# A change to a kernel

A Trainium2 kernel in raw Bass. Each change is traced through the code before it is run; then its result is given, and at the end why.

## The inputs

From the reference program:

~~~python
kernel_name = 'mk_dlrm_tower_d1_rec_r8_5889e6'
~~~

The reference program's inputs, by name, type and shape:

~~~text
dense_ctx: float32 [512, 16]
ids: int32 [512, 32]
tbl_0: float32 [1250, 64]
tbl_1: float32 [1250, 64]
tbl_2: float32 [12500, 64]
tbl_3: float32 [1250, 64]
tbl_4: float32 [12500, 64]
tbl_5: float32 [1250, 64]
tbl_6: float32 [12500, 64]
tbl_7: float32 [1250, 64]
tbl_8: float32 [1000, 64]
tbl_9: float32 [12500, 64]
tbl_10: float32 [125000, 64]
tbl_11: float32 [1250, 64]
tbl_12: float32 [1250, 64]
tbl_13: float32 [12500, 64]
tbl_14: float32 [12500, 64]
tbl_15: float32 [125000, 64]
tbl_16: float32 [1250, 64]
tbl_17: float32 [1000, 64]
tbl_18: float32 [1250, 64]
tbl_19: float32 [125000, 64]
tbl_20: float32 [1250, 64]
tbl_21: float32 [1000, 64]
tbl_22: float32 [1250, 64]
tbl_23: float32 [12500, 64]
tbl_24: float32 [1250, 64]
tbl_25: float32 [1250, 64]
tbl_26: float32 [1250, 64]
tbl_27: float32 [1250, 64]
tbl_28: float32 [1250, 64]
tbl_29: float32 [1250, 64]
tbl_30: float32 [1250, 64]
tbl_31: float32 [1250, 64]
W_top1: float32 [272, 512]
b_top1: float32 [512]
W_top2: float32 [512, 256]
b_top2: float32 [256]
W_top3: float32 [256, 1]
L0_rec_kernel: float32 [64, 496, 64]
L0_rec_W: float32 [256, 496]
L0_rec_b: float32 [256]
~~~

## The kernel

This version passes the check below.

~~~python
from contextlib import ExitStack
import concourse.bass as bass
from concourse import mybir
F32 = mybir.dt.float32
U32 = mybir.dt.uint32
I32 = mybir.dt.int32
ALU = mybir.AluOpType
ACT = mybir.ActivationFunctionType
P = 128
BATCH = 512
FIELDS = 32
EMB = 64
D1 = 256
CTX = 16
H1, H2 = 512, 256
BT = BATCH // P
CHUNKS = FIELDS // 2
SET = 4
FIRST_FIELDS = [8, 17, 21, 26, 27, 28, 29, 30]
ID_ROWS = [(0, slice(8, 18, 9)), (2, slice(21, 22)), (3, slice(26, 31))]
ONE_HOTS = len(FIRST_FIELDS) // 2
PICK = [(8, 10)] * 3 + [(10, 0)] * 5
PICK_ORDER = [(c, r, f) for c in range(ONE_HOTS) for r in range(10) for f in (2 * c, 2 * c + 1) if r < PICK[f][0]]
LAST_PICK = [max(n for n, pick in enumerate(PICK_ORDER) if pick[0] == c) for c in range(ONE_HOTS)]
FIELD = FIRST_FIELDS + [f for f in range(FIELDS) if f not in FIRST_FIELDS]
V_ROWS = 125
PER = 10
RUN = 4
OH_RING = 6
GROUP = []
for c in range(CHUNKS):
    across = [(c, False, [[(i, 2 * c), (i, 2 * c + 1)] for i in (2 * a, 2 * a + 1)]) for a in range(c)]
    within = [(c, True, [[(2 * a + 1, 2 * a), (2 * a + 2, 2 * a + 3)] for a in (c - 3, c - 1)])] if c % SET == SET - 1 else []
    at = (1 - len(GROUP)) % RUN
    GROUP += across[:at] + within + across[at:]
GROUPS = len(GROUP)
NT = 2 * GROUPS
WITHIN = [g for g in range(GROUPS) if GROUP[g][1]]
FIRST_GROUP = [min(g for g in range(GROUPS) if GROUP[g][0] == c) if c else 0 for c in range(CHUNKS)]
BLOCK, BLOCK_OF = [], []
for g, (_, within, tiles) in enumerate(GROUP):
    BLOCK_OF.append(len(BLOCK))
    if within:
        BLOCK.append(((2 * g + 1, (1, ), tiles[1][1][0]), (2 * g, (0, ), tiles[0][0][0])))
        BLOCK.append(((2 * g, (1, ), tiles[0][1][0]), (2 * g + 1, (0, ), tiles[1][0][0])))
    else:
        BLOCK.append(((2 * g, (0, 1), tiles[0][0][0]), (2 * g + 1, (0, 1), tiles[1][0][0])))
BLOCKS = len(BLOCK)
KS = 8
SLICES = BLOCKS // KS
MATRICES = [BLOCK[s * KS + k][half] for s in range(SLICES) for half in range(2) for k in range(KS)]
NM = len(MATRICES)
FIRST_CHUNK = [min(GROUP[g][0] for g in range(GROUPS) if BLOCK_OF[g] >= s * KS) for s in range(SLICES)]
COLS = 4
SLOTS = 16
WINS = -(-NT // (COLS * SLOTS))
REDUCES = NT // COLS
CTX_ROWS = 96
K_EARLY = 4
DMA_ROWS = 112
T_RING = 3
PROD_RING = RUN + 2
G_RING = 8
LEAD = 3
ROWS_RING = 4
FLIGHT = 2
REST = 320
HALF = BATCH // 2
def pair_index(i, j):
    return i * FIELDS - i * (i + 1) // 2 + (j - i - 1)
def reduced_after(g):
    return range(max(0, (g - RUN - 1) // 2), (g - 1) // 2) if g % RUN == 1 else range(0)
def plan():
    steps, chunks = [], 0
    for g in range(GROUPS):
        while chunks < CHUNKS and (chunks < max(2, ONE_HOTS) or g >= FIRST_GROUP[chunks] - min(LEAD, (chunks - 1) // 2)):
            steps.append(("fill", chunks))
            chunks += 1
        steps.append(("group", g))
    return steps
def build(nc, ids, ids_t, iota, pick, tables, kern, w_pairs, b_int, ctx_rows, w_ctx_rows, w1, b1, w2, b2, w3, ident, selector, out):
    steps = plan()
    with ExitStack() as ctx:
        def sb(name, shape, dt=F32):
            return ctx.enter_context(nc.sbuf_tensor(name, shape, dt))
        def sem(name):
            return ctx.enter_context(nc.semaphore(name))
        ids_sb = sb("ids_sb", [P, BT, FIELDS], U32)
        id_rows = sb("id_rows", [2 * ONE_HOTS, BATCH], I32)
        id_rows_f = sb("id_rows_f", [2 * ONE_HOTS, BATCH])
        ids_bc = sb("ids_bc", [V_ROWS, 2 * ONE_HOTS, BATCH])
        iota_sb = sb("iota_sb", list(iota.shape))
        gathered = sb("gathered", [P, G_RING, BT, 2 * EMB])
        x_sb = sb("x_sb", [P, CHUNKS, BATCH])
        own_sb = sb("own_sb", [P, SET // 2, BATCH])
        k_sb = sb("k_sb", [P, BLOCKS, P])
        spare = k_sb[0:V_ROWS, BLOCKS // 2:].rearrange("p g m -> p (g m)")
        one_hot = spare[:, 0:OH_RING * BATCH].rearrange("p (r n) -> p r n", n=BATCH)
        table_sb = spare[:, OH_RING * BATCH:OH_RING * BATCH + 2 * ONE_HOTS * PER * EMB].rearrange(
            "p (f r e) -> p f r e", r=PER, e=EMB)
        prod = sb("prod", [P, PROD_RING, 2, BATCH])
        pair_sums = sb("pair_sums", [P, WINS, BATCH])
        ident_sb = sb("ident_sb", [P, P])
        sel_sb = sb("sel_sb", [P, 2 * 32 - 2])
        w_pairs_sb = sb("w_pairs_sb", [P, WINS, D1])
        ctx_sb = sb("ctx_sb", [P, BATCH])
        w_ctx_sb = sb("w_ctx_sb", [P, H1])
        w1_sb = sb("w1_sb", [P, D1 // P, H1])
        w2_sb = sb("w2_sb", [P, H1 // P, H2])
        w3_sb = sb("w3_sb", [P, H2 // P])
        w3_wide = sb("w3_wide", [P, H2 // P, 32])
        b_int_sb = sb("b_int_sb", [P, D1 // P])
        b1_sb = sb("b1_sb", [P, H1 // P])
        b2_sb = sb("b2_sb", [P, H2 // P])
        y_sb = sb("y_sb", [P, P])
        rest_sb = sb("rest_sb", [P, REST])
        z_sb = own_sb[:, 0:2]
        h1_sb = prod[:, 0:2].rearrange("p a b n -> p (a b) n")
        h2_sb = prod[:, 2]
        t_ps = ctx.enter_context(nc.psum_tensor("t_ps", [P, T_RING, 2, BATCH], F32))
        tp_ps = ctx.enter_context(nc.psum_tensor("tp_ps", [P, BATCH], F32))
        sum_ps = ctx.enter_context(nc.psum_tensor("sum_ps", [P, BATCH], F32))
        ids_ps = [t_ps[0:V_ROWS, f // 2 % T_RING, f % 2, :] for f in range(2 * ONE_HOTS)]
        z_ps = [tp_ps[:], t_ps[:, (GROUPS - 3) % T_RING, 1, :]]
        y_ps = t_ps[:, (GROUPS - 3) % T_RING, 0, 0:P]
        h1_ps = [t_ps[:, g % T_RING, h, :] for g in (GROUPS - 2, GROUPS - 1) for h in range(2)]
        h2_ps = [[bank[:, 0:HALF] for bank in banks] for banks in ((sum_ps, tp_ps), h1_ps[0:2])]
        ids_in = sem("ids_in")
        iota_in = sem("iota_in")
        id_rows_in = sem("id_rows_in")
        id_rows_ready = sem("id_rows_ready")
        ids_spread = sem("ids_spread")
        ids_kept = sem("ids_kept")
        sel_in = sem("sel_in")
        picks_in = [sem(f"picks_in{f}") for f in range(2 * ONE_HOTS)]
        ident_in = sem("ident_in")
        late_in = sem("late_in")
        w3_cleared = sem("w3_cleared")
        w3_ready = sem("w3_ready")
        k_in = [sem(f"k_in{s}") for s in range(SLICES)]
        rows_in = [sem(f"rows_in{r}") for r in range(ROWS_RING)]
        one_hot_ready = sem("one_hot_ready")
        one_hot_used = sem("one_hot_used")
        filled = sem("filled")
        x_ready = sem("x_ready")
        t_ready = sem("t_ready")
        prod_ready = sem("prod_ready")
        prod_used = sem("prod_used")
        window_kept = sem("window_kept")
        z_done = sem("z_done")
        z_kept_a = sem("z_kept_a")
        z_kept_v = sem("z_kept_v")
        h1_done = sem("h1_done")
        h1_kept_a = sem("h1_kept_a")
        h1_kept_v = sem("h1_kept_v")
        h2_done = sem("h2_done")
        h2_kept_a = sem("h2_kept_a")
        h2_kept_v = sem("h2_kept_v")
        y_done = sem("y_done")
        rested = sem("rested")
        y_kept = sem("y_kept")
        stored = sem("stored")
        block = ctx.enter_context(nc.Block())
        LATE = [(w_pairs_sb[:], w_pairs), (w1_sb[:], w1[0:D1].rearrange("(k p) n -> p k n", p=P)),
                (w2_sb[:], w2.rearrange("(k p) n -> p k n", p=P)), (ctx_sb[0:CTX_ROWS], ctx_rows),
                (ctx_sb[CTX_ROWS:CTX_ROWS + CTX], ctx_rows[0:CTX]), (w_ctx_sb[0:CTX_ROWS], w_ctx_rows),
                (w_ctx_sb[CTX_ROWS:CTX_ROWS + CTX], w_ctx_rows[0:CTX]),
                (w3_sb[:], w3), (b_int_sb[:], b_int), (b1_sb[:], b1), (b2_sb[:], b2)]
        n_late = 16 * len(LATE)
        @block.sync
        def _(sp):
            sp.dma_start(ids_sb[:], ids.bitcast(U32).rearrange("(t p) f -> p t f", p=P)).then_inc(ids_in, 16)
            sp.dma_start(ident_sb[:], ident).then_inc(ident_in, 16)
            for f, field in enumerate(FIRST_FIELDS):
                if f == 4:
                    sp.wait_ge(one_hot_ready, OH_RING)
                per = PICK[f][0]
                table = tables[field].rearrange("(p r) e -> p (r e)", r=per)
                for rows in (slice(0, DMA_ROWS), slice(DMA_ROWS, V_ROWS)):
                    sp.dma_start(table_sb[rows, f, 0:per].rearrange("p r e -> p (r e)"), table[rows]).then_inc(picks_in[f], 16)
            sp.dma_start(sel_sb[:], selector).then_inc(sel_in, 16)
            for s in range(SLICES):
                if s == 1:
                    sp.wait_ge(filled, 1)
                if s == 2:
                    sp.wait_ge(filled, ONE_HOTS)
                if s >= K_EARLY:
                    sp.wait_ge(filled, max(ONE_HOTS, FIRST_CHUNK[s] - 3))
                if FIRST_CHUNK[s] >= 9 and FIRST_CHUNK[s - 1] < 9:
                    for dst, src in LATE:
                        sp.dma_start(dst, src).then_inc(late_in, 16)
                for half in range(2):
                    n = (2 * s + half) * KS * P
                    sp.dma_start(k_sb[half * EMB:(half + 1) * EMB, KS * s:KS * (s + 1), :].rearrange("p g m -> p (g m)"),
                                 kern[:, n:n + KS * P]).then_inc(k_in[s], 16)
            sp.wait_ge(y_kept, 1)
            sp.dma_start(out.rearrange("(t n) a -> t (n a)", t=BT), y_sb[::32, :]).then_inc(stored, 16)
            sp.wait_ge(stored, 16)
        @block.gpsimd
        def _(pool):
            pool.memset(w3_wide[:], 0.0).then_inc(w3_cleared, 1)
            pool.wait_ge(ids_in, 16)
            for n in range(CHUNKS - ONE_HOTS):
                if n >= G_RING:
                    pool.wait_ge(filled, n - G_RING + ONE_HOTS + 1)
                for f in range(2):
                    field = FIELD[2 * (n + ONE_HOTS) + f]
                    for t in range(BT):
                        k = (2 * n + f) * BT + t
                        landed = k - FLIGHT
                        if landed >= 0:
                            pool.wait_ge(rows_in[landed % ROWS_RING], 16 * (landed // ROWS_RING + 1))
                        pool.indirect_dma_start(
                            gathered[:, n % G_RING, t, f * EMB:(f + 1) * EMB], None, tables[field],
                            bass.IndirectOffsetOnAxis(ap=ids_sb[:, t, field:field + 1], axis=0),
                        ).then_inc(rows_in[k % ROWS_RING], 16)
                        if k:
                            pool.wait_ge(rested, k)
                        pool.memset(rest_sb[:], 0.0).then_inc(rested, 1)
        @block.tensor
        def _(pe):
            def spread_ids():
                pe.wait_ge(ident_in, 16)
                pe.wait_ge(id_rows_ready, 1)
                for f in range(2 * ONE_HOTS):
                    if f >= 2 * T_RING:
                        pe.wait_ge(ids_kept, f - 2 * T_RING + 1)
                    pe.matmul(ids_ps[f], ident_sb[0:2 * ONE_HOTS, f:f + 1].broadcast_to([2 * ONE_HOTS, V_ROWS]), id_rows_f[:],
                              start=True, stop=True).then_inc(ids_spread, 1)
            def pick_rows(c):
                if c:
                    pe.wait_ge(x_ready, 2 * c)
                for n, (chunk, r, f) in enumerate(PICK_ORDER):
                    if chunk == c:
                        if r == 0:
                            pe.wait_ge(picks_in[f], 32)
                        pe.wait_ge(one_hot_ready, n + 1)
                        half = f % 2 * EMB
                        mm = pe.matmul(tp_ps[half:half + EMB, :], table_sb[:, f, r, :], one_hot[:, n % OH_RING, :],
                                       start=(r == 0), stop=(r == PICK[f][0] - 1))
                        mm.then_inc(filled if n == LAST_PICK[c] else one_hot_used, 1)
            def turn(c):
                n = c - ONE_HOTS
                pe.wait_ge(x_ready, 2 * c)
                for rows in rows_in:
                    pe.wait_ge(rows, 16 * (n + 1) * 2 * BT // ROWS_RING)
                for t in range(BT):
                    mm = pe.transpose(tp_ps[:, t * P:(t + 1) * P], gathered[:, n % G_RING, t], ident_sb[:])
                mm.then_inc(filled, 1)
            def products(g):
                c, within, tiles = GROUP[g]
                k = BLOCK_OF[g]
                for s in range(SLICES):
                    if k <= s * KS < k + 1 + within:
                        pe.wait_ge(k_in[s], 32)
                if g >= T_RING:
                    pe.wait_ge(prod_ready, g - T_RING + 1)
                if g == 0:
                    pe.wait_ge(ids_kept, 2 * ONE_HOTS)
                if g == FIRST_GROUP[c]:
                    pe.wait_ge(x_ready, 2 * (c + 1))
                t = t_ps[:, g % T_RING]
                low, high = slice(0, EMB), slice(EMB, P)
                if not within:
                    a = tiles[0][0][0] // 2
                    pe.matmul(t[:, 0, :], k_sb[low, k, :], x_sb[low, a, :], start=True, stop=True)
                    pe.matmul(t[:, 1, :], k_sb[high, k, :], x_sb[high, a, :], start=True, stop=True).then_inc(t_ready, 1)
                    return
                a = c - SET + 1
                pe.matmul(t[low, 0, :], k_sb[high, k, low], x_sb[high, a, :], start=True, stop=True)
                pe.matmul(t[high, 1, :], k_sb[low, k, high], x_sb[low, a + 3, :], start=True, stop=True)
                for q in reduced_after(g):
                    reduce(q)
                pe.matmul(t[low, 1, :], k_sb[high, k + 1, low], x_sb[high, a + 2, :], start=True, stop=True)
                pe.matmul(t[high, 0, :], k_sb[low, k + 1, high], x_sb[low, a + 1, :], start=True,
                          stop=True).then_inc(t_ready, 1)
            def reduce(q):
                w, k = q // SLOTS, q % SLOTS
                if q == 0:
                    pe.wait_ge(sel_in, 16)
                pe.wait_ge(prod_ready, 2 * q + 2)
                if k == 0 and w >= 1:
                    pe.wait_ge(window_kept, w)
                for j in range(COLS):
                    t = COLS * q + j
                    mm = pe.matmul(sum_ps[32 * j:32 * j + 32, :], sel_sb[:, 30 - 2 * k:62 - 2 * k],
                                   prod[:, (t // 2) % PROD_RING, t % 2, :], start=(k == 0),
                                   stop=(k == SLOTS - 1 or q == REDUCES - 1), tile_position=(0, 32 * j))
                mm.then_inc(prod_used, 1)
            def z_of(m, wins):
                for w in wins:
                    mm = pe.matmul(z_ps[m], w_pairs_sb[:, w, m * P:(m + 1) * P], pair_sums[:, w, :],
                                   start=(w == 0), stop=(w == WINS - 1))
                return mm
            spread_ids()
            for kind, n in steps:
                if kind == "fill":
                    if n < ONE_HOTS:
                        pick_rows(n)
                    else:
                        turn(n)
                else:
                    products(n)
                    for q in reduced_after(n) if n not in WITHIN else ():
                        reduce(q)
            pe.wait_ge(late_in, n_late)
            pe.wait_ge(window_kept, WINS - 1)
            z_of(0, range(WINS - 1))
            pe.wait_ge(prod_ready, GROUPS - 2)
            z_of(1, range(WINS - 1))
            for q in range(REDUCES - RUN // 2, REDUCES):
                reduce(q)
            for n in range(H1 // P):
                rows = slice(32 * n, 32 * n + CTX)
                pe.matmul(h1_ps[n], w_ctx_sb[rows, n * P:(n + 1) * P], ctx_sb[rows, :], start=True, stop=False)
            pe.wait_ge(window_kept, WINS)
            for m in range(2):
                z_of(m, [WINS - 1]).then_inc(z_done, 1)
            for m in range(2):
                pe.wait_ge((z_kept_a, z_kept_v)[m], 1)
                for n in range(H1 // P):
                    mm = pe.matmul(h1_ps[n], w1_sb[:, m, n * P:(n + 1) * P], z_sb[:, m, :], start=False, stop=(m == 1))
                    if m == 1:
                        mm.then_inc(h1_done, 1)
            for half in range(2):
                part = slice(half * HALF, (half + 1) * HALF)
                for m in range(H1 // P):
                    if half == 0:
                        pe.wait_ge((h1_kept_a, h1_kept_v)[m % 2], m // 2 + 1)
                    for n in range(H2 // P):
                        mm = pe.matmul(h2_ps[half][n], w2_sb[:, m, n * P:(n + 1) * P], h1_sb[:, m, part],
                                       start=(m == 0), stop=(m == H1 // P - 1))
                        if m == H1 // P - 1:
                            mm.then_inc(h2_done, 1)
            pe.wait_ge(w3_ready, 1)
            for half in range(2):
                pe.wait_ge(h2_kept_a, half + 1)
                pe.wait_ge(h2_kept_v, half + 1)
                for m in range(H2 // P):
                    for t in (2 * half, 2 * half + 1):
                        mm = pe.matmul(y_ps[32 * t:32 * t + 32, :], w3_wide[:, m, :], h2_sb[:, m, t * P:(t + 1) * P],
                                       start=(m == 0), stop=(m == H2 // P - 1), tile_position=(0, 32 * t))
            mm.then_inc(y_done, 1)
        @block.scalar
        def _(act):
            for f, rows in ID_ROWS:
                here = ids_t[rows]
                act.dma_start(id_rows[f:f + here.shape[0], :], here).then_inc(id_rows_in, 16)
            for rows in (slice(0, DMA_ROWS), slice(DMA_ROWS, V_ROWS)):
                act.dma_start(iota_sb[rows], iota[rows]).then_inc(iota_in, 16)
            for f in range(2 * ONE_HOTS):
                act.wait_ge(ids_spread, f + 1)
                act.copy(ids_bc[:, f, :], ids_ps[f]).then_inc(ids_kept, 1)
            def keep_window(w):
                act.wait_ge(prod_used, min(SLOTS * (w + 1), REDUCES))
                act.copy(pair_sums[:, w, :], sum_ps[:]).then_inc(window_kept, 1)
            for kind, n in steps:
                if kind == "fill":
                    act.wait_ge(filled, n + 1)
                    act.copy(x_sb[:, n, :], tp_ps[:]).then_inc(x_ready, 1)
                    rows = slice(n % 2 * EMB, (n % 2 + 1) * EMB)
                    if n >= SET and n % SET == 0:
                        act.wait_ge(prod_ready, WITHIN[n // SET - 1] + 1)
                    act.copy(own_sb[rows, n % SET // 2, :], tp_ps[rows, :]).then_inc(x_ready, 1)
                else:
                    for q in reduced_after(n):
                        if q % SLOTS == SLOTS - 1:
                            keep_window(q // SLOTS)
            keep_window(WINS - 1)
            act.wait_ge(late_in, n_late)
            act.wait_ge(w3_cleared, 1)
            act.copy(w3_wide[:, :, 0:1], w3_sb[:].rearrange("p (m a) -> p m a", a=1)).then_inc(w3_ready, 1)
            act.wait_ge(z_done, 1)
            act.activation(z_sb[:, 0, :], z_ps[0], ACT.Identity, bias=b_int_sb[:, 0:1]).then_inc(z_kept_a, 1)
            for m in (0, 2):
                act.wait_ge(h1_done, m + 1)
                act.activation(h1_sb[:, m, :], h1_ps[m], ACT.Relu, bias=b1_sb[:, m:m + 1]).then_inc(h1_kept_a, 1)
            for half in range(2):
                part = slice(half * HALF, (half + 1) * HALF)
                act.wait_ge(h2_done, 2 * half + 1)
                act.activation(h2_sb[:, 0, part], h2_ps[half][0], ACT.Relu, bias=b2_sb[:, 0:1]).then_inc(h2_kept_a, 1)
            act.wait_ge(y_done, 1)
            act.copy(y_sb[:], y_ps).then_inc(y_kept, 1)
        @block.vector
        def _(dve):
            dve.wait_ge(id_rows_in, 16 * len(ID_ROWS))
            dve.tensor_copy(id_rows_f[:], id_rows[:]).then_inc(id_rows_ready, 1)
            dve.wait_ge(iota_in, 32)
            for n, (c, r, f) in enumerate(PICK_ORDER):
                if r == 0:
                    dve.wait_ge(ids_kept, f + 1)
                if n >= OH_RING:
                    last = n - OH_RING
                    chunks = len([k for k in LAST_PICK if k <= last])
                    if last in LAST_PICK:
                        dve.wait_ge(filled, chunks)
                    else:
                        dve.wait_ge(one_hot_used, last + 1 - chunks)
                dve.tensor_scalar(one_hot[:, n % OH_RING, :], ids_bc[:, f, :],
                                  iota_sb[:, PICK[f][1] + r:PICK[f][1] + r + 1], None, ALU.is_equal).then_inc(one_hot_ready, 1)
            for g in range(GROUPS):
                c, within, _ = GROUP[g]
                dve.wait_ge(t_ready, g + 1)
                if g >= PROD_RING:
                    dve.wait_ge(prod_used, (g - PROD_RING) // 2 + 1)
                if within:
                    dve.wait_ge(x_ready, 2 * (c + 1))
                    q = own_sb[:]
                else:
                    dve.wait_ge(x_ready, 2 * c + 1)
                    q = x_sb[:, c:c + 1, :].broadcast_to([P, 2, BATCH])
                dve.tensor_tensor(prod[:, g % PROD_RING], t_ps[:, g % T_RING], q, ALU.mult).then_inc(prod_ready, 1)
            dve.wait_ge(late_in, n_late)
            dve.wait_ge(z_done, 2)
            dve.tensor_scalar(z_sb[:, 1, :], z_ps[1], b_int_sb[:, 1:2], None, ALU.add).then_inc(z_kept_v, 1)
            for m in (1, 3):
                dve.wait_ge(h1_done, m + 1)
                dve.tensor_scalar(h1_sb[:, m, :], h1_ps[m], b1_sb[:, m:m + 1], 0.0, ALU.add, ALU.max).then_inc(h1_kept_v, 1)
            for half in range(2):
                part = slice(half * HALF, (half + 1) * HALF)
                dve.wait_ge(h2_done, 2 * half + 2)
                dve.tensor_scalar(h2_sb[:, 1, part], h2_ps[half][1], b2_sb[:, 1:2], 0.0, ALU.add, ALU.max).then_inc(h2_kept_v, 1)
def kernel(**inputs):
    import numpy as np
    import concourse.bacc as bacc
    from concourse.bass_utils import run_bass_kernel_spmd
    kern = np.asarray(inputs["L0_rec_kernel"])
    w = np.asarray(inputs["L0_rec_W"])
    matrices = np.zeros((EMB, NM, 2, EMB), kern.dtype)
    for m, (t, halves, i) in enumerate(MATRICES):
        for h in halves:
            _, j = GROUP[t // 2][2][t % 2][h]
            a, b = FIELD[i], FIELD[j]
            pair = pair_index(min(a, b), max(a, b))
            matrices[:, m, h, :] = kern[:, pair, :].T if a < b else kern[:, pair, :]
    w_pairs = np.zeros((P, WINS, D1), w.dtype)
    for t in range(NT):
        for h in range(2):
            a, b = sorted(FIELD[i] for i in GROUP[t // 2][2][t % 2][h])
            q, k = t // COLS, t // COLS % SLOTS
            w_pairs[32 * (t % COLS) + 2 * k + h, q // SLOTS, :] = w[:, pair_index(a, b)]
    def three_times(rows):
        out = np.zeros((CTX_ROWS, rows.shape[1]), rows.dtype)
        for k in range(3):
            out[32 * k:32 * k + CTX] = rows
        return out
    selector = np.zeros((P, 62), np.float32)
    selector[0:EMB, 30] = 1
    selector[EMB:P, 31] = 1
    row_numbers = [np.arange(V_ROWS)[:, None] * per + np.arange(per) for per in (10, 8)]
    pick = np.zeros((P, 3 * EMB), np.float32)
    pick[np.arange(P), EMB + np.arange(P) % EMB] = 1
    arrays = {
        "ids_t": np.asarray(inputs["ids"]).T,
        "iota": np.concatenate(row_numbers, axis=1).astype(np.float32),
        "pick": pick,
        "ids": np.asarray(inputs["ids"]),
        **{f"tbl_{f}": np.asarray(inputs[f"tbl_{f}"]) for f in range(FIELDS)},
        "kern": matrices.reshape(EMB, NM * P),
        "w_pairs": w_pairs,
        "b_int": np.asarray(inputs["L0_rec_b"]).reshape(-1, P).T,
        "ctx_rows": three_times(np.asarray(inputs["dense_ctx"]).T),
        "w_ctx_rows": three_times(np.asarray(inputs["W_top1"])[D1:]),
        "w1": np.asarray(inputs["W_top1"]),
        "b1": np.asarray(inputs["b_top1"]).reshape(-1, P).T,
        "w2": np.asarray(inputs["W_top2"]),
        "b2": np.asarray(inputs["b_top2"]).reshape(-1, P).T,
        "w3": np.asarray(inputs["W_top3"]).reshape(-1, P).T,
        "ident": np.eye(P, dtype=np.float32),
        "selector": selector,
    }
    nc = bacc.Bacc("TRN2", target_bir_lowering=False, num_devices=1)
    arrays = {f"in_{name}": np.ascontiguousarray(a) for name, a in arrays.items()}
    aps = {name[3:]: nc.dram_tensor(name, a.shape, mybir.dt.from_np(a.dtype), kind="ExternalInput").ap()
           for name, a in arrays.items()}
    tables = [aps.pop(f"tbl_{f}") for f in range(FIELDS)]
    out = nc.dram_tensor("out_y", (BATCH, 1), F32, kind="ExternalOutput").ap()
    build(nc, tables=tables, out=out, **aps)
    return run_bass_kernel_spmd(nc, [arrays], core_ids=[0]).results[0]["out_y"]
~~~

## The check

Each version is built for the chip and then run in the instruction-level simulator with its race detector on. The run must end, and the outputs must be finite and agree with the reference within bounds. A version can fail by a data race, a semaphore race, a deadlock, NaN or inf, wrong values, a read of memory that it has not written, or a refusal by the build. The simulator fills memory that was never written with NaN and refuses most reads of bytes that still belong to an earlier tile.

## Change 1, to the kernel above

~~~diff
--- before.py
+++ after.py
@@ -4,6 +4,7 @@
 F32 = mybir.dt.float32
 U32 = mybir.dt.uint32
 I32 = mybir.dt.int32
+F16 = mybir.dt.float16
 ALU = mybir.AluOpType
 ACT = mybir.ActivationFunctionType
 P = 128
@@ -65,6 +66,8 @@
 ROWS_RING = 4
 FLIGHT = 2
 REST = 320
+LATE_LARGE = 3
+WARM = 2
 HALF = BATCH // 2
 def pair_index(i, j):
     return i * FIELDS - i * (i + 1) // 2 + (j - i - 1)
@@ -87,7 +90,8 @@
             return ctx.enter_context(nc.semaphore(name))
         ids_sb = sb("ids_sb", [P, BT, FIELDS], U32)
         id_rows = sb("id_rows", [2 * ONE_HOTS, BATCH], I32)
-        id_rows_f = sb("id_rows_f", [2 * ONE_HOTS, BATCH])
+        id_rows_h = sb("id_rows_h", [2 * ONE_HOTS, BATCH], F16)
+        ident_h = sb("ident_h", [2 * ONE_HOTS, 2 * ONE_HOTS], F16)
         ids_bc = sb("ids_bc", [V_ROWS, 2 * ONE_HOTS, BATCH])
         iota_sb = sb("iota_sb", list(iota.shape))
         gathered = sb("gathered", [P, G_RING, BT, 2 * EMB])
@@ -114,6 +118,7 @@
         b2_sb = sb("b2_sb", [P, H2 // P])
         y_sb = sb("y_sb", [P, P])
         rest_sb = sb("rest_sb", [P, REST])
+        zeros = sb("zeros", [P, BATCH])
         z_sb = own_sb[:, 0:2]
         h1_sb = prod[:, 0:2].rearrange("p a b n -> p (a b) n")
         h2_sb = prod[:, 2]
@@ -129,6 +134,8 @@
         iota_in = sem("iota_in")
         id_rows_in = sem("id_rows_in")
         id_rows_ready = sem("id_rows_ready")
+        ident_ready = sem("ident_ready")
+        zeros_ready = sem("zeros_ready")
         ids_spread = sem("ids_spread")
         ids_kept = sem("ids_kept")
         sel_in = sem("sel_in")
@@ -186,13 +193,13 @@
                     sp.wait_ge(filled, ONE_HOTS)
                 if s >= K_EARLY:
                     sp.wait_ge(filled, max(ONE_HOTS, FIRST_CHUNK[s] - 3))
-                if FIRST_CHUNK[s] >= 9 and FIRST_CHUNK[s - 1] < 9:
-                    for dst, src in LATE:
-                        sp.dma_start(dst, src).then_inc(late_in, 16)
                 for half in range(2):
                     n = (2 * s + half) * KS * P
                     sp.dma_start(k_sb[half * EMB:(half + 1) * EMB, KS * s:KS * (s + 1), :].rearrange("p g m -> p (g m)"),
                                  kern[:, n:n + KS * P]).then_inc(k_in[s], 16)
+                late = s - (SLICES - LATE_LARGE - 1)
+                for dst, src in LATE[max(late, 0):late + 1 if late < LATE_LARGE else len(LATE)]:
+                    sp.dma_start(dst, src).then_inc(late_in, 16)
             sp.wait_ge(y_kept, 1)
             sp.dma_start(out.rearrange("(t n) a -> t (n a)", t=BT), y_sb[::32, :]).then_inc(stored, 16)
             sp.wait_ge(stored, 16)
@@ -219,13 +226,17 @@
                         pool.memset(rest_sb[:], 0.0).then_inc(rested, 1)
         @block.tensor
         def _(pe):
+            def warm_up():
+                pe.wait_ge(zeros_ready, 1)
+                for _ in range(WARM):
+                    pe.matmul(sum_ps[:], zeros[:, 0:P], zeros[:], start=True, stop=True)
             def spread_ids():
-                pe.wait_ge(ident_in, 16)
+                pe.wait_ge(ident_ready, 1)
                 pe.wait_ge(id_rows_ready, 1)
                 for f in range(2 * ONE_HOTS):
                     if f >= 2 * T_RING:
                         pe.wait_ge(ids_kept, f - 2 * T_RING + 1)
-                    pe.matmul(ids_ps[f], ident_sb[0:2 * ONE_HOTS, f:f + 1].broadcast_to([2 * ONE_HOTS, V_ROWS]), id_rows_f[:],
+                    pe.matmul(ids_ps[f], ident_h[:, f:f + 1].broadcast_to([2 * ONE_HOTS, V_ROWS]), id_rows_h[:],
                               start=True, stop=True).then_inc(ids_spread, 1)
             def pick_rows(c):
                 if c:
@@ -241,6 +252,8 @@
                         mm.then_inc(filled if n == LAST_PICK[c] else one_hot_used, 1)
             def turn(c):
                 n = c - ONE_HOTS
+                if n == 0:
+                    pe.wait_ge(ident_in, 16)
                 pe.wait_ge(x_ready, 2 * c)
                 for rows in rows_in:
                     pe.wait_ge(rows, 16 * (n + 1) * 2 * BT // ROWS_RING)
@@ -292,6 +305,7 @@
                     mm = pe.matmul(z_ps[m], w_pairs_sb[:, w, m * P:(m + 1) * P], pair_sums[:, w, :],
                                    start=(w == 0), stop=(w == WINS - 1))
                 return mm
+            warm_up()
             spread_ids()
             for kind, n in steps:
                 if kind == "fill":
@@ -383,8 +397,11 @@
             act.copy(y_sb[:], y_ps).then_inc(y_kept, 1)
         @block.vector
         def _(dve):
+            dve.memset(zeros[:], 0.0).then_inc(zeros_ready, 1)
             dve.wait_ge(id_rows_in, 16 * len(ID_ROWS))
-            dve.tensor_copy(id_rows_f[:], id_rows[:]).then_inc(id_rows_ready, 1)
+            dve.tensor_copy(id_rows_h[:], id_rows[:]).then_inc(id_rows_ready, 1)
+            dve.wait_ge(ident_in, 16)
+            dve.tensor_copy(ident_h[:], ident_sb[0:2 * ONE_HOTS, 0:2 * ONE_HOTS]).then_inc(ident_ready, 1)
             dve.wait_ge(iota_in, 32)
             for n, (c, r, f) in enumerate(PICK_ORDER):
                 if r == 0:
~~~

### Trace

1. The diff, in order:
- `F16`, `LATE_LARGE = 3` and `WARM = 2` are new constants.
- `id_rows_f` becomes `id_rows_h` [8, 512] fp16. `ident_h` [8, 8] fp16 and `zeros` [128, 512] fp32 are new.
- Semaphores `ident_ready` and `zeros_ready` are new.
- The SP loop loses the conditional block of `LATE` DMAs and gains a slice of `LATE` issued after each `k_sb` slice, on `late_in`.
- PE gains `warm_up()`, which writes `sum_ps`. `spread_ids` waits on `ident_ready` and reads the fp16 tiles. `turn` waits on `ident_in` for its first trip.
- DVE gains a memset of `zeros` and a cast into `ident_h`. Its id cast now writes fp16.

2. Does fp16 hold the ids? A one-hot table has 125 * 10 = 1250 or 125 * 8 = 1000 rows, so the largest id is 1249. Integers up to 2048 are exact in fp16. The identity holds only 0 and 1. Each spread output is one product of 1 with an id, plus zeros, accumulated in fp32. The `is_equal` comparison receives the same numbers as before.

3. Who writes the new operands before PE reads them? `dve.tensor_copy(id_rows_h[:], id_rows[:])` follows the wait for `id_rows_in` at 48 and increments `id_rows_ready`. `dve.tensor_copy(ident_h[:], ident_sb[0:8, 0:8])` follows `dve.wait_ge(ident_in, 16)` and increments `ident_ready`. PE waits for both at 1. Both matmul operands are fp16, start at partition 0 and span 8 partitions. The output is 125 partitions by 512 fp32, one bank. This place closes.

4. `turn` still reads fp32 `ident_sb`. The first turn is c = 4, n = 0, and now waits `ident_in` for 16. Later turns follow it in PE order. `pick_rows` does not read the identity, so the moved wait covers every reader of `ident_sb` on PE.

5. Can `warm_up` harm `sum_ps`? PE waits `zeros_ready`, which the DVE memset increments on completion. Two matmuls write zeros over one bank. The next writer is `reduce(0)`, with `start=(k == 0)` true, on PE as well. The Trainium skill's PSUM page says matmuls start and complete in program order, so these writes are ordered. ACT first reads `sum_ps` after `prod_used` reaches 16. There is no clash, and stale sums are overwritten.

6. SBUF growth is 2048 + 16 - 1024 = 1040 bytes per partition. The large tiles (`k_sb` 65536, `x_sb` 32768, `prod` 24576, `gathered` 16384, `ids_bc` 16384) and the remainder total about 193 thousand bytes, against roughly 208 KiB = 212992. Space closes.

7. The moved DMAs need the actual counts. `across` contributes 0 + 1 + ... + 15 = 120 groups. `within` contributes one group at each of c = 3, 7, 11, 15, so 4. Therefore GROUPS = 124, BLOCKS = 120 + 2 * 4 = 128, and SLICES = 128 / 8 = 16. `LATE` has 11 entries: `w_pairs`, `w1`, `w2`, two for ctx, two for w_ctx, `w3`, and three biases. Thus `n_late` = 176.

8. `late = s - (SLICES - LATE_LARGE - 1)` is s - 12. The slice is `LATE[max(late, 0):late + 1 if late < LATE_LARGE else len(LATE)]`. The conditional is the upper bound alone. At the end of the loop:
- s = 12: `LATE[0:1]`
- s = 13: `LATE[1:2]`
- s = 14: `LATE[2:3]`
- s = 15: late = 3, `LATE[3:11]`

Those trips give each of the 11 transfers once.

9. What happens on the early trips, where late is negative? The lower bound is clamped to 0, but the upper bound is not, and a negative upper bound counts from the end of the list.
- s = 0: late = -12, `LATE[0:-11]`, empty for 11 entries
- s = 1: late = -11, `LATE[0:-10]`, one entry
- s = 2: late = -10, `LATE[0:-9]`, two entries
- s = 6: late = -6, `LATE[0:-5]`, six entries
- s = 10: late = -2, `LATE[0:-1]`, ten entries
- s = 11: late = -1, `LATE[0:0]`, empty

The extra DMAs number 1 + 2 + ... + 10 = 55, so 66 are issued in all and `late_in` ends at 1056 instead of 176.

10. Are the repeated writes ordered? `w_pairs_sb[:]` is written at s = 1 and again at s = 2. Between the two SP has `sp.wait_ge(filled, ONE_HOTS)`, which PE increments with no dependence on `late_in` or on the first `w_pairs` DMA. The other instructions between them are `k_sb` DMAs. No SP line waits on `late_in`. The DMA page of the Trainium skill says two DMAs through the same queue are not ordered; only the full completion semaphore orders them. The s = 1 and s = 2 transfers are therefore two unordered writes to the same SBUF bytes. At s = 3 both `w_pairs_sb` and `w1_sb` are overwritten likewise, and so on. That the bytes are identical does not create an order.

11. What do the readers see? PE does `pe.wait_ge(late_in, n_late)`, 176. Eleven completed transfers satisfy it, and 1 + 2 + 3 + 4 + 5 = 15 are issued by s = 5. The wait no longer identifies the last writes. PE reads `ctx_sb` and `w_ctx_sb` while the s = 15 rewrite is covered only by increments that others can replace. `w3_sb` and the bias reads on ACT and DVE have the same gap with the s = 15 transfers. That is a second fault, a wait that the surplus increments can meet, reached only near the end of the kernel.

12. Remaining place: could a late DMA hit aliased memory? `spare` lies in `k_sb` from block 64, and the LATE destinations are separate tensors, so the one-hot area is untouched. The k slices keep their own waits on `filled`.

13. Weighing: the casts, the warm-up and the identity wait hold. The negative slice end does not. It is certain at build time, since the loop is unrolled. The earliest consequence is the pair of unordered writes to `w_pairs_sb` at s = 1 and s = 2, well before any wait on `late_in`. The `late_in` wait that the surplus increments can meet ranks second by time. The forecast is a data race reported on those repeated DMA writes.

Verdict before the run: it fails with a data race (chance of passing: 4 in 100).

### Result

The version failed with a data race.

~~~text
RaceCondition: Single-core race (core 0)
WRITE(w_pairs_sb) without proper synchronization with prior op WRITE(w_pairs_sb) that updates late_in to 16, but this WRITE only waited on late_in >= 0. Both are SDMA packets (numbered per (queue, engine) ring, over the whole run, in the order their producers registered them): prior is packets on HWDGE queue of SP (qSPDynamicHW) engines 0,1,2,3,4,5,6,7,8,9,10,11,12,13,14,15 (#23 on engine 0); current is packets on HWDGE queue of SP (qSPDynamicHW) engines 0,1,2,3,4,5,6,7,8,9,10,11,12,13,14,15 (#26 on engine 0): same ring (engine 0), but no packet from #23 up to (not including) #26 carries DMB o [cut]
Prior Instruction I-77 :  SP DMACopy out=[dt.float32@w_pairs_sb_set:[[1024, 128], [1, 1024]]] in=[dt.float32@in_w_pairs_set:[[1024, 128], [1, 1024]]] queue=qSPDynamicHW mode=Copy oob_is_err=True cce_op=AluOpType.bypass single_packet=False ant_dge_precooked=True  update:S[late_in]+=16
Current Instruction I-81 :  SP DMACopy out=[dt.float32@w_pairs_sb_set:[[1024, 128], [1, 1024]]] in=[dt.float32@in_w_pairs_set:[[1024, 128], [1, 1024]]] queue=qSPDynamicHW mode=Copy oob_is_err=True cce_op=AluOpType.bypass single_packet=False ant_dge_precooked=True  update:S[late_in]+=16
~~~

## Trying a fix

Steps 9 and 10 found it: prior I-77 is the `w_pairs_sb` write at s = 1, raising `late_in` to 16; current I-81 is its repeat at s = 2, which waited only for `late_in` >= 0. The text is cut after "DMB o". The upper slice bound needs clamping.

~~~diff
--- before.py
+++ after.py
@@ -199,5 +199,5 @@
                                  kern[:, n:n + KS * P]).then_inc(k_in[s], 16)
                 late = s - (SLICES - LATE_LARGE - 1)
-                for dst, src in LATE[max(late, 0):late + 1 if late < LATE_LARGE else len(LATE)]:
+                for dst, src in LATE[max(late, 0):max(late + 1, 0) if late < LATE_LARGE else len(LATE)]:
                     sp.dma_start(dst, src).then_inc(late_in, 16)
             sp.wait_ge(y_kept, 1)
~~~

For s = 0 to 11 the slice becomes `LATE[0:0]`; s = 12, 13 and 14 issue one entry each and s = 15 issues eight. Each destination is written once, and `late_in` ends at 176, so the waits for `n_late` cover every transfer. SP waits on no consumer of these tiles, so no cycle appears. The small remaining risk is a hidden fault in the fp16 spread or warm-up; the casts, waits and PSUM order all hold. Chance of passing: 94 in 100.

The patched version passed the check.

The run confirms that clamping the upper bound removes the race, and no second fault shows; the patched version was not run on a chip. The patch cures the fault, keeps the whole change and gives up no overlap. The forecast's "SP waits on no consumer of these tiles" is too wide: ACT reads them and `sp.wait_ge(y_kept, 1)` waits for ACT, but only after every `LATE` transfer is issued, so no cycle arises.

## Why change 1 failed

The deciding rule is that a write after an earlier write is not ordered by sharing a queue; issuing the second DMA after a wait, made by the issuing engine or reached through another engine, for the first DMA's full completion count orders the two. The Trainium skill's DMA page gives that semaphore as the ordering. Before the change the conditional block was entered on one trip, so each destination was written once.

On a chip the reported pair writes identical bytes, which is likely harmless by itself. The surplus increments are the real exposure: 176 can be reached before s = 15 delivers `b2_sb`, whose only DMA is there, so its reader is unprotected. Whether timing would expose this is not run.

The trace in hindsight. The forecast of a data race was right, and by the real cause. Step 9 decided it by running the negative upper bounds, and step 10 named the pair at s = 1 and s = 2 that the message prints. Recounted and holding: 124 groups, 128 blocks, 16 slices, 55 extra DMAs, 1056 final increments, 1040 bytes of growth. The message did not reach the `late_in` fault of step 11; the patched version lacks it, since it issues exactly 11 transfers. The fp16 ids, the warm-up and the moved identity wait stand unchanged in the patched version, whose simulator pass supports steps 2 to 5.

To carry over. When a loop's trip number is turned into slice bounds for DMAs, evaluate both bounds on the trips before the intended first one, since a negative end can still select entries, and compare the number issued with the count awaited.
